# A change to a kernel

A Trainium2 kernel in Tile. Each change is traced through the code before it is run; then its result is given, and at the end why.

## The inputs

From the reference program:

~~~python
kernel_name = 'mk_gps_d2_gnn_r16_e8e491'
~~~

The reference program's inputs, by name, type and shape:

~~~text
x: float32 [625, 512]
src: int32 [10000]
dst: int32 [10000]
edge_type_2: int32 [10000]
L0_gnn_basis1: float32 [30, 512, 512]
L0_gnn_att1: float32 [2, 30]
L0_gnn_gate_w1: float32 [2, 512, 1]
L0_gnn_root1: float32 [512, 512]
L0_gnn_bias1: float32 [512]
L0_gnn_basis2: float32 [30, 512, 512]
L0_gnn_att2: float32 [2, 30]
L0_gnn_gate_w2: float32 [2, 512, 1]
L0_gnn_root2: float32 [512, 512]
L0_gnn_bias2: float32 [512]
L0_mix_kqv_w: float32 [512, 1536]
L0_mix_kqv_b: float32 [1536]
L0_mix_proj_w: float32 [512, 512]
L0_mix_proj_b: float32 [512]
L0_mix_n1_g: float32 [512]
L0_mix_n1_b: float32 [512]
L0_mix_n2_g: float32 [512]
L0_mix_n2_b: float32 [512]
L0_mix_mlp_w1: float32 [512, 512]
L0_mix_mlp_b1: float32 [512]
L0_mix_mlp_w2: float32 [512, 512]
L0_mix_mlp_b2: float32 [512]
L0_mix_w: float32 [256, 512]
L0_ffn_router_w: float32 [64, 512]
L0_ffn_w1: float32 [128, 512]
L0_ffn_b1: float32 [128]
L0_ffn_w2: float32 [512, 128]
L0_ffn_b2: float32 [512]
L1_gnn_norm1_g: float32 [512]
L1_gnn_norm1_b: float32 [512]
L1_gnn_norm2_g: float32 [512]
L1_gnn_norm2_b: float32 [512]
L1_gnn_W_conv: float32 [512, 512]
L1_gnn_b_conv: float32 [512]
L1_gnn_Wq: float32 [512, 512]
L1_gnn_Wk: float32 [512, 512]
L1_gnn_Wv: float32 [512, 512]
L1_gnn_Wo: float32 [512, 512]
L1_gnn_proj: float32 [256, 64]
L1_mix_w_qkv: float32 [1536, 512]
L1_mix_w_proj: float32 [512, 512]
L1_mix_b_proj: float32 [512]
L1_ffn_Wg: float32 [512, 8]
L1_ffn_bg: float32 [8]
L1_ffn_W1: float32 [8, 512, 2048]
L1_ffn_b1: float32 [8, 2048]
L1_ffn_W2: float32 [8, 2048, 512]
L1_ffn_b2: float32 [8, 512]
~~~

## The kernel

This version passes the check below. Parts that the changes do not touch are left out, as marked.

~~~python
from contextlib import ExitStack
import numpy as np
import concourse.bass as bass
import concourse.tile as tile
from concourse import mybir
from concourse.bass import ds
from concourse._compat import with_exitstack
F32 = mybir.dt.float32
F32R = mybir.dt.float32r
F16 = mybir.dt.float16
BF16 = mybir.dt.bfloat16
I32 = mybir.dt.int32
U32 = mybir.dt.uint32
AF = mybir.ActivationFunctionType
OP = mybir.AluOpType
AX = mybir.AxisListType
PSUM = bass.MemoryType.PSUM
N, D = 625, 512
TP, NT = 125, 5
FC, FW = 4, 628
HALF = 314
E = 10000
EP, ET = 125, 80
NB, NR = 30, 2
CAPT = 9
NKEY = 2 * NT
NS = NKEY * CAPT
OD1, OD2 = 320, 352
BLK = 8
@with_exitstack
def gps_kernel(ctx: ExitStack, tc: tile.TileContext, I: dict, out: bass.AP, dbg=None):
    nc = tc.nc
    V, S, G, T, Q = nc.vector, nc.scalar, nc.gpsimd, nc.tensor, nc.sync
    def dump(name, ap):
        if dbg is not None:
            dbg(tc, name, ap)
    cp = ctx.enter_context(tc.tile_pool(name="cp", bufs=1))
    big = ctx.enter_context(tc.tile_pool(name="big", bufs=1))
    sm = ctx.enter_context(tc.tile_pool(name="sm", bufs=2))
    dram = ctx.enter_context(tc.tile_pool(name="dram", bufs=1, space=bass.MemoryType.DRAM))
    top = ExitStack()
    bp_ = []
    NF, NW, NBAS = 8, 8, 6
    def ftile(name, dt=F32):
        return big.tile([128, 2576], dt, tag="F", name=name, bufs=NF)
    def fm(t):
        return t[:, : FC * FW].rearrange("p (c n) -> p c n", c=FC)
    def tm(t):
        return t[:TP, : NT * D].rearrange("p (t d) -> p t d", t=NT)
    def wtile(name, dt=F32):
        return big.tile([128, 2048], dt, tag="W", name=name, bufs=NW)
    def w4(t):
        return t.rearrange("p (c o) -> p c o", c=FC)
    def f32(ap):
        return ap.bitcast(F32)
    jp = cp.tile([128, 128], I32, name="jp")
    G.iota(jp, pattern=[[1, 128]], base=0, channel_multiplier=-1)
    ident = cp.tile([128, 128], F32, name="ident")
    V.tensor_scalar(ident, jp, 0.0, None, op0=OP.is_equal)
    tri = cp.tile([128, 128], BF16, name="tri")
    V.tensor_scalar(tri, jp, 0.0, None, op0=OP.is_gt)
    onesb = cp.tile([128, 128], BF16, name="onesb")
    V.memset(onesb, 1.0)
    ones_r = cp.tile([128, 128], F32R, name="ones_r")
    V.memset(f32(ones_r), 1.0)
    eps5, eps3 = 1e-5, 1e-3
    def colbias(name, n=FC):
        t = cp.tile([128, n], F32, name="c_" + name)
        Q.dma_start(t, I[name])
        return t
    def rowbias(name, tag="rb", src=None, bufs=1):
        a = I[name] if src is None else src
        t = sm.tile([128, D], F32, name="r_" + name, tag=tag, bufs=bufs)
        Q.dma_start(t[:TP], bass.AP(tensor=a.tensor, offset=a.offset, ap=[[0, TP], [1, D]]))
        return t[:TP]
    def split_w(raw, name, lo_eng=None):
        hi = wtile(name + "_hi", F32R)
        lo = wtile(name + "_lo", F32R)
        S.copy(hi, raw)
        (lo_eng or G).tensor_tensor(lo, raw, f32(hi), op=OP.subtract)
        return w4(hi), w4(lo)
    def load_w(src, name, scale=None, lo_eng=None):
        raw = wtile(name + "_raw")
        Q.dma_start(w4(raw), src.rearrange("(c p) o -> p c o", p=128))
        if scale is None:
            return split_w(raw, name, lo_eng)
        hi = wtile(name + "_hi", F32R)
        lo = wtile(name + "_lo", F32R)
        for c in range(FC):
            S.activation(w4(hi)[:, c], w4(raw)[:, c], AF.Copy, scale=scale[:, c : c + 1])
            V.scalar_tensor_tensor(w4(lo)[:, c], w4(raw)[:, c], scale[:, c : c + 1],
                                   f32(w4(hi)[:, c]), op0=OP.mult, op1=OP.subtract)
        return w4(hi), w4(lo)
    def rsqrt(var, eps, p, n):
        r = sm.tile([p, 4, n], F32, name="rsq", tag="rsq")
        ve, vh, y, t = (r[:, k] for k in range(4))
        V.tensor_scalar_add(ve, var, eps)
        V.tensor_single_scalar(t.bitcast(I32), ve.bitcast(I32), 1, op=OP.arith_shift_right)
        V.tensor_scalar(y.bitcast(I32), t.bitcast(I32), -1.0, float(0x5F3759DF), op0=OP.mult, op1=OP.add)
        V.tensor_scalar_mul(vh, ve, -0.5)
        for _ in range(3):
            V.tensor_tensor(t, y, y, op=OP.mult)
            V.tensor_tensor(t, t, vh, op=OP.mult)
            V.scalar_tensor_tensor(y, t, 1.5, y, op0=OP.add, op1=OP.mult)
        return y
    def layernorm(src, eps, dst):
        mv = sm.tile([TP, NT, 2], F32, name="ln_mv", tag="ln_mv")
        for t in range(NT):
            st = sm.tile([TP, 6], F32, name="ln_st", tag="ln_st")
            V.bn_stats(st, src[:, t])
            V.bn_aggr(mv[:, t], st)
        rs = rsqrt(mv[:, :, 1], eps, TP, NT)
        for t in range(NT):
            V.tensor_scalar(dst[:, t], src[:, t], mv[:, t, 0:1], rs[:, t : t + 1],
                            op0=OP.subtract, op1=OP.mult)
    def pad(t):
        V.memset(f32(t)[:, :, N:FW], 0.0)
    L = ExitStack()
    bp_.append(top.enter_context(tc.tile_pool(name="bas", bufs=1)))
    pp = L.enter_context(tc.tile_pool(name="pp", bufs=1, space=PSUM))
    def ps2(name):
        return pp.tile([128, 2, 512], F32, tag="mm", name=name, bufs=2)
    def ps1(name):
        return pp.tile([128, 512], F32, tag="b", name=name, bufs=3)
    def to_fm(src, name, full=None, split=True):
        if split:
            hi, lo = fm(ftile(name + "_hi", F32R)), fm(ftile(name + "_lo", F32R))
            pad(hi)
            pad(lo)
        if full is not None:
            pad(full)
        for t in range(NT):
# ... lines 133 to 136 left out
            if split:
                S.copy(hi[:, :, sl], ps[:, :, :TP])
                V.tensor_tensor(lo[:, :, sl], ps[:, :, :TP], f32(hi[:, :, sl]), op=OP.subtract)
            if full is not None:
                V.tensor_copy(full[:, :, sl], ps[:, :, :TP])
        return (hi, lo) if split else None
    def mm_fm(ps, pairs, m, first=True, last=True):
        n = len(pairs)
        for i, ((wh, wl), (xh, xl)) in enumerate(pairs):
            for c in range(FC):
                wm = slice(128 * m, 128 * m + 128)
                seq = [(wh, xh), (wh, xl), (wl, xh)]
                for j, (w, x) in enumerate(seq):
                    for h in range(2):
                        T.matmul(ps[:, h, :HALF], w[:, c, wm], x[:, c, HALF * h : HALF * h + HALF],
                                 start=first and i == 0 and c == 0 and j == 0,
                                 stop=last and i == n - 1 and c == FC - 1 and j == 2)
    def mm_tm(ps, pairs, t, ncols=512):
        n = len(pairs)
        for i, ((xh, xl), (wh, wl)) in enumerate(pairs):
            for c in range(FC):
                sl = slice(TP * t, TP * t + TP)
                seq = [(xh, wh), (xh, wl), (xl, wh)]
                for j, (x, w) in enumerate(seq):
                    T.matmul(ps, x[:, c, sl], w[:, c, :ncols], start=i == 0 and c == 0 and j == 0,
                             stop=i == n - 1 and c == FC - 1 and j == 2)
    def v2(ps):
        return ps[:, :, :HALF]
    def h2(ap):
        return ap.rearrange("p (h n) -> p h n", h=2)
# ... lines 167 to 170 left out
    for nm in ("src", "dst", "edge_type_2"):
        ti = sm.tile([EP, ET], I32, name="ei_" + nm, tag="ei", bufs=1)
        Q.dma_start(ti, I[nm].rearrange("(p t) -> p t", p=EP))
        tf = cp.tile([EP, ET], F32, name="ef_" + nm)
        V.tensor_copy(tf, ti)
        edges[nm] = tf
    bias1 = colbias("L0_gnn_bias1")
    n1g, n1b = colbias("L0_mix_n1_g"), colbias("L0_mix_n1_b")
# ... lines 179 to 187 left out
    for ly in (1, 2):
        a = I[f"L0_gnn_att{ly}"]
        t = cp.tile([128, NR, NB], F32, name=f"att{ly}")
        Q.dma_start(t, bass.AP(tensor=a.tensor, offset=a.offset, ap=[[0, 128], [NB, NR], [1, NB]]))
        b = cp.tile([120, 144], F32, name=f"attbd{ly}")
        V.memset(b, 0.0)
        for r in range(NR):
            for ic in range(4):
                k = 16 + r * 64 + ic * 16
                Q.dma_start(b[ic * NB : ic * NB + NB, k : k + 1], a[r].rearrange("(b o) -> b o", o=1))
        att[ly] = (t, b)
    xn_t = ftile("xn")
    xn = tm(xn_t)
    layernorm(tm(x_sb), eps5, xn)
    dump("xn", xn)
    AT = [cp.tile([128, NT, FW], F32R, name=f"AT{r}") for r in range(NR)]
    def build_adjacency():
        base = ftile("adj")
        off = [ET * NKEY]
        def carve(p, shape, dt, at=None):
            n = -(-int(np.prod(shape)) * (4 if dt in (F32, I32) else 2) // 4)
            o = off[0] if at is None else at
            if at is None:
                off[0] += n
            t = base[:p, o : o + n]
            t = t if dt == F32 else t.bitcast(dt)
            if len(shape) == 2:
                t = t.rearrange("p (a b) -> p a b", b=shape[1])
            return t
        srcf, dstf, tyf = edges["src"], edges["dst"], edges["edge_type_2"]
        for r in range(NR):
            V.memset(f32(AT[r])[:, :, N:FW], 0.0)
        io10 = carve(128, [NKEY], F32)
        G.iota(io10, pattern=[[1, NKEY]], base=0, channel_multiplier=0,
               allow_small_or_imprecise_dtypes=True)
        ioS = carve(128, [NS], F16)
        G.iota(ioS, pattern=[[1, NS]], base=0, channel_multiplier=0,
               allow_small_or_imprecise_dtypes=True)
        io128 = carve(128, [128], F16)
        G.iota(io128, pattern=[[1, 128]], base=0, channel_multiplier=0,
               allow_small_or_imprecise_dtypes=True)
        it = carve(EP, [ET], F32)
        V.tensor_scalar(it, srcf, float(TP), None, op0=OP.is_ge)
        for k in range(2, NT):
            V.scalar_tensor_tensor(it, srcf, float(TP * k), it, op0=OP.is_ge, op1=OP.add)
        il1 = carve(EP, [ET], F32)
        V.scalar_tensor_tensor(il1, it, -float(TP), srcf, op0=OP.mult, op1=OP.add)
        V.tensor_scalar_add(il1, il1, 1.0)
        j1 = carve(EP, [ET], F32)
        V.tensor_scalar_add(j1, dstf, 1.0)
        key = carve(EP, [ET], F32)
        V.scalar_tensor_tensor(key, tyf, float(NT), it, op0=OP.mult, op1=OP.add)
        oh = carve(EP, [ET, NKEY], BF16)
        V.tensor_tensor(oh, key.rearrange("p (t o) -> p t o", o=1).broadcast_to([EP, ET, NKEY]),
                        io10[:EP].rearrange("p (o k) -> p o k", o=1).broadcast_to([EP, ET, NKEY]),
                        op=OP.is_equal)
        pt = ps1("ab_tot")
        for k in range(NKEY):
            T.matmul(pt[:ET, k : k + 1], oh[:, :, k], onesb[:EP, 0:1], start=True, stop=True)
        totb = carve(ET, [NKEY], BF16)
        V.tensor_copy(totb, pt[:ET, :NKEY])
        pv = carve(ET, [ET, NKEY], BF16)
        V.tensor_tensor(pv, tri[:ET, :ET].rearrange("p (t o) -> p t o", o=1).broadcast_to([ET, ET, NKEY]),
                        totb.rearrange("p (o k) -> p o k", o=1).broadcast_to([ET, ET, NKEY]),
                        op=OP.mult)
        rk = ps2("ab_rank")
        hw = ET * NKEY // 2
        ohf = oh.rearrange("p t k -> p (t k)")
        pvf = pv.rearrange("p t k -> p (t k)")
        for h in range(2):
            T.matmul(rk[:EP, h, :hw], tri[:EP, :EP], ohf[:, hw * h : hw * h + hw], start=True, stop=False)
            T.matmul(rk[:EP, h, :hw], onesb[:ET, :EP], pvf[:, hw * h : hw * h + hw], start=False, stop=True)
        prod = carve(EP, [ET, NKEY], F32, at=0)
        pf = prod.rearrange("p t k -> p (t k)")
        V.tensor_tensor(pf.rearrange("p (h n) -> p h n", h=2), rk[:EP, :, :hw],
                        ohf.rearrange("p (h n) -> p h n", h=2), op=OP.mult)
        pos = carve(EP, [ET], F32)
        V.tensor_reduce(pos, prod, axis=AX.X, op=OP.add)
        pc = ps1("ab_cnt")
        T.matmul(pc[:, :NKEY], onesb[:ET, :], totb, start=True, stop=True)
        cm = carve(128, [1], F32)
        V.tensor_reduce(cm, pc[:, :NKEY], axis=AX.X, op=OP.max)
        flag = cp.tile([128, 1], I32, name="flag")
        V.tensor_copy(flag, cm)
        posi = carve(EP, [ET], I32)
        V.tensor_copy(posi, pos)
        V.tensor_single_scalar(posi, posi, 7, op=OP.arith_shift_right)
        hi = carve(EP, [ET], F32)
        V.tensor_copy(hi, posi)
        slo = carve(EP, [ET], F32)
        V.scalar_tensor_tensor(slo, hi, -128.0, pos, op0=OP.mult, op1=OP.add)
        shi = carve(EP, [ET], F32)
        V.scalar_tensor_tensor(shi, key, float(CAPT), hi, op0=OP.mult, op1=OP.add)
        ioN = carve(128, [N + 1], F16, at=2 * NS)[:, :N]
        G.iota(ioN, pattern=[[1, N]], base=1, channel_multiplier=0,
               allow_small_or_imprecise_dtypes=True)
        pp_ = ps1("ab_perm")
        for t in range(ET):
            sh = sm.tile([EP, 128 + 2 * NS], F16, name="sh", tag="U", bufs=2)
            so = sh[:, :128]
            V.tensor_scalar(so, io128[:EP], slo[:, t : t + 1], None, op0=OP.is_equal)
            hh = sh[:, 128:].rearrange("p (a s) -> p a s", a=2)
            V.tensor_scalar(hh[:, 0], ioS[:EP], shi[:, t : t + 1], il1[:, t : t + 1],
                            op0=OP.is_equal, op1=OP.mult)
            V.tensor_scalar(hh[:, 1], ioS[:EP], shi[:, t : t + 1], j1[:, t : t + 1],
                            op0=OP.is_equal, op1=OP.mult)
            T.matmul(pp_[:, : 2 * NS], so, sh[:, 128:],
                     start=t == 0, stop=t == ET - 1)
        srt = carve(128, [2, NS], F32, at=0)
        S.copy(srt.rearrange("p a s -> p (a s)"), pp_[:, : 2 * NS])
        for k in range(NKEY):
            r, i = divmod(k, NT)
            pa = ps2("ab_a")
            for s in range(CAPT):
                col = k * CAPT + s
                oo = sm.tile([128, N + TP], F16, name="oo", tag="T", bufs=3)
                oi = oo[:, N:]
                V.tensor_scalar(oi, ioN[:, :TP], srt[:, 0, col : col + 1], None, op0=OP.is_equal)
                oj = oo[:, :N]
                V.tensor_scalar(oj, ioN, srt[:, 1, col : col + 1], None, op0=OP.is_equal)
                for jt in range(NT):
                    b, q = divmod(jt, 4)
                    T.matmul(pa[:TP, b, TP * q : TP * q + TP], oj[:, TP * jt : TP * jt + TP], oi,
                             start=s == 0 and q == 0, stop=s == CAPT - 1, skip_group_check=True)
            dst = AT[r][:TP, :, TP * i : TP * i + TP]
            S.copy(dst[:, :4], pa[:TP, 0, : 4 * TP].rearrange("p (q n) -> p q n", q=4))
            S.copy(dst[:, 4], pa[:TP, 1, :TP])
        return flag
    flag = build_adjacency()
    ATf = [dram.tile([NT, TP, FW], F32, name=f"ATf{r}") for r in range(NR)]
    ASf = dram.tile([NT, TP, FW], F32, name="ASf")
    ALLE = (mybir.EngineType.PE, mybir.EngineType.Activation, mybir.EngineType.DVE, mybir.EngineType.Pool, mybir.EngineType.SP)
    def crowded():
        return nc.values_load(flag[0:1, 0:1], min_val=0, max_val=E) > CAPT * 128
    def dense_adjacency():
        iof = sm.tile([128, N], F32, name="iof", tag="T", bufs=3)
        G.iota(iof, pattern=[[1, N]], base=0, channel_multiplier=0, allow_small_or_imprecise_dtypes=True)
        zero = sm.tile([128, N + TP], F16, name="zero", tag="T", bufs=3)
        V.memset(zero, 0.0)
        ecol = {k: I[k].rearrange("(p t) -> p t", p=EP) for k in ("src", "dst", "edge_type_2")}
        def count(part, row, col, r, dst):
            ps = ps2("dn")
            for h in range(2):
                T.matmul(ps[:TP, h, :HALF], zero[:EP, :TP], zero[:EP, :HALF], start=True, stop=False, skip_group_check=True)
            with tc.For_i(0, ET) as t:
                ei = sm.tile([EP, 3], I32, name="dn_i", tag="rb", bufs=1)
                for k, nm in enumerate((row, col, "edge_type_2")):
                    Q.dma_start(ei[:, k : k + 1], ecol[nm][:, ds(t, 1)])
                ef = sm.tile([EP, 4], F32, name="dn_f", tag="gate")
                V.tensor_copy(ef[:, :3], ei)
                V.tensor_scalar_add(ef[:, 0:1], ef[:, 0:1], -float(TP * part))
                V.tensor_single_scalar(ef[:, 3:4], ef[:, 2:3], float(r) if r is not None else 0.0,
                                       op=OP.is_equal if r is not None else OP.is_ge)
                oh = sm.tile([EP, FW + TP], F16, name="dn_o", tag="U", bufs=2)
                V.memset(oh, 0.0)
                V.tensor_scalar(oh[:, FW:], iof[:EP, :TP], ef[:, 0:1], None, op0=OP.is_equal)
                V.tensor_scalar(oh[:, :N], iof[:EP], ef[:, 1:2], ef[:, 3:4], op0=OP.is_equal, op1=OP.mult)
                for h in range(2):
                    T.matmul(ps[:TP, h, :HALF], oh[:, FW:], oh[:, HALF * h : HALF * h + HALF],
                             start=False, stop=False, skip_group_check=True)
            o = sm.tile([TP, FW], F32, name="dn_out", tag="T", bufs=3)
            V.tensor_copy(h2(o), ps[:TP, :, :HALF])
            Q.dma_start(dst, o)
        for part in range(NT):
            for r in range(NR):
                count(part, "dst", "src", r, ATf[r][part])
            count(part, "src", "dst", None, ASf[part])
    dump("AT0", f32(AT[0][:TP]))
    dump("AT1", f32(AT[1][:TP]))
    def mix0():
# ... lines 358 to 362 left out
        for c in range(FC):
# ... lines 364 to 367 left out
            full = sm.tile([128, N], F32, name="hfull", tag="T", bufs=3)
# ... lines 369 to 373 left out
        wT = {}
        wraw = wtile("mixw_raw")
        ww = w4(wraw)[:, :, :256]
        Q.dma_start(ww, I["L0_mix_w"].rearrange("(c p) o -> p c o", p=128))
        wt = wtile("mixw", F32R).rearrange("p (a c o) -> p a c o", a=2, c=FC)
        S.copy(wt[:, 0], ww)
        G.tensor_tensor(wt[:, 1], ww, f32(wt[:, 0]), op=OP.subtract)
        wT = (wt[:, 0], wt[:, 1])
        half_c = cp.tile([128, 2], F32, name="half_c")
        V.memset(half_c, -0.5)
        def feature_side(which, off):
            W = load_w(I["L0_mix_kqv_w"][:, 512 * off : 512 * off + 512], "kqv%d" % off)
            xh, xl = fm(ftile(which + "T_hi", F32R)), fm(ftile(which + "T_lo", F32R))
            pxd = ps1(which + "_xd")
            for m in range(FC):
# ... lines 389 to 393 left out
                sq = sm.tile([128, FW], F32, name="sq", tag="T", bufs=3)
# ... lines 395 to 398 left out
            nxd = sm.tile([TP, 2 * NT], F32, name="nxd", tag="nxd")
# ... lines 400 to 406 left out
        for t, ps, nx in feature_side("k", 0):
            e = sm.tile([TP, 256], F32, name="kpe", tag="U", bufs=2)
# ... lines 409 to 413 left out
        for t, ps, nx in feature_side("q", 1):
            e = sm.tile([TP, 256], F32, name="kpe", tag="U", bufs=2)
# ... lines 416 to 422 left out
        VW = 514
# ... lines 424 to 427 left out
        W = load_w(I["L0_mix_kqv_w"][:, 1024:1536], "kqv2")
        vb = rowbias("L0_mix_kqv_b_v")
        for t in range(NT):
            ps = ps1("v")
            mm_tm(ps[:TP], [(hT, W)], t)
            vf = sm.tile([TP, D], F32, name="vf", tag="U", bufs=2)
# ... lines 434 to 452 left out
        for t in range(NT):
# ... lines 454 to 460 left out
            den = sm.tile([TP, 1], F32, name="den", tag="den")
# ... lines 462 to 466 left out
        W = load_w(I["L0_mix_proj_w"], "proj")
# ... lines 468 to 480 left out
        for c in range(FC):
# ... lines 482 to 485 left out
            full = sm.tile([128, N], F32, name="hfull", tag="T", bufs=3)
# ... lines 487 to 491 left out
        W = load_w(I["L0_mix_mlp_w1"], "mlp1")
        gT = (fm(ftile("gT_hi", F32R)), fm(ftile("gT_lo", F32R)))
        for m in range(FC):
            ps = ps2("mlp1")
            mm_fm(ps, [(W, yT)], m)
            full = sm.tile([128, FW], F32, name="gfull", tag="T", bufs=3)
# ... lines 498 to 500 left out
        W = load_w(I["L0_mix_mlp_w2"], "mlp2")
        b2 = rowbias("L0_mix_mlp_b2")
        for t in range(NT):
            ps = ps1("mlp2")
            mm_tm(ps[:TP], [(gT, W)], t)
            G.tensor_tensor(y2[:, t], y2[:, t], b2, op=OP.add)
            xr = sm.tile([TP, D], F32, name="xr", tag="U", bufs=2)
            Q.dma_start(xr, I["x"][TP * t : TP * t + TP])
            G.tensor_tensor(y2[:, t], y2[:, t], xr, op=OP.add)
            V.tensor_tensor(y2[:, t], y2[:, t], ps[:TP], op=OP.add)
        return y2
    xmix = mix0()
    dump("xmix", xmix)
    def relation_weights(ly, od):
        n = D - od
        at, abd = att[ly]
        raws = [w4(wtile(f"w{ly}_{r}")) for r in range(NR)]
        bd, bp = I[f"basisd{ly}"], I[f"basisp{ly}"]
        for b in range(NB):
            for hf in range(2):
                bt = bp_[0].tile([128, 2, od], F32, tag="B", name="bas", bufs=NBAS)
                Q.dma_start(bt, bd[b, hf])
                for r in range(NR):
                    o = raws[r][:, 2 * hf : 2 * hf + 2, :od]
                    if b == 0:
                        V.tensor_scalar(o, bt, at[:, r, b : b + 1], None, op0=OP.mult)
                    else:
                        V.scalar_tensor_tensor(o, bt, at[:, r, b : b + 1], o, op0=OP.mult, op1=OP.add)
        for blk in range(BLK if n else 0):
            ps = pp.tile([128, 512], F32, tag="cb", name="comb", bufs=1)
            for hf in range(4):
                bt = bp_[0].tile([120, 4, n], F32, tag="B", name="basp", bufs=NBAS)
                Q.dma_start(bt, bp[blk, hf])
                for g in range(4):
                    gg = hf * 4 + g
                    T.matmul(ps[:, :n], abd[:, 16 - gg : 144 - gg], bt[:, g], start=gg == 0, stop=gg == 15)
            for r in range(NR):
                p0 = 64 * (blk % 2)
                S.copy(raws[r][p0 : p0 + 64, blk // 2, od:], ps[64 * r : 64 * r + 64, :n])
        return raws
    def gates(gw, XT, name):
        ps = ps2(name)
        mm_fm(ps, [(gw, XT)], 0)
        gs = sm.tile([2, FW], F32, name=name + "_s", tag="T", bufs=3)
        S.activation(h2(gs), ps[:2, :, :HALF], AF.Sigmoid)
        pt = ps1(name + "_t")
        for t in range(NT):
            T.transpose(pt[:TP, 2 * t : 2 * t + 2], gs[:, TP * t : TP * t + TP], ident[:2, :2])
        g = sm.tile([TP, NT, NR], F32, name=name, tag="gate")
        V.tensor_copy(g.rearrange("p t r -> p (t r)"), pt[:TP, : NT * NR])
        return g
    gate_w = {}
    for ly in (1, 2):
        raw = sm.tile([128, FC, NR], F32, name="gwraw", tag="gwraw")
        Q.dma_start(raw, I[f"gate{ly}"])
        t = cp.tile([128, 2, FC, 2], F32R, name=f"gw{ly}")
        S.copy(t[:, 0], raw)
        V.tensor_tensor(t[:, 1], raw, f32(t[:, 0]), op=OP.subtract)
        gate_w[ly] = t
    def gate_stationary(ly):
        wt = wtile("gate", F32R)
        V.memset(f32(wt[:, :1024]), 0.0)
        v = wt[:, :1024].rearrange("p (a c o) -> p a c o", a=2, c=FC)
        for a in range(2):
            V.tensor_copy(v[:, a, :, :NR], f32(gate_w[ly][:, a]))
        return v[:, 0], v[:, 1]
    def aggregate_dense(src_d, g, r, z):
        for m in range(FC):
            ps = ps2("zd")
            for t in range(NT):
                y = sm.tile([TP, 128], F32, name="yd", tag="U", bufs=2)
                Q.dma_start(y, src_d[:, t, 128 * m : 128 * m + 128])
                V.tensor_scalar(y, y, g[:, t, r : r + 1], None, op0=OP.mult)
                a = sm.tile([TP, FW], F32, name="ad", tag="T", bufs=3)
                Q.dma_start(a, ATf[r][t])
                for h in range(2):
                    T.matmul(ps[:, h, :HALF], y, a[:, HALF * h : HALF * h + HALF], start=t == 0, stop=t == NT - 1)
            S.copy(h2(z[0][:, m]), v2(ps))
            V.tensor_tensor(h2(z[1][:, m]), v2(ps), h2(f32(z[0][:, m])), op=OP.subtract)
    def aggregate(ysrc, g, r, ly):
        yh, yl = ftile("yg_hi", F32R), ftile("yg_lo", F32R)
        yh, yl = tm(yh), tm(yl)
# ... lines 583 to 596 left out
            V.tensor_tensor(h2(zl[:, m]), v2(ps), h2(f32(zh[:, m])), op=OP.subtract)
        return zh, zl
    xm_d = dram.tile([TP, NT, D], F32, name="xm_d")
    Q.dma_start(xm_d, xmix)
    raws = relation_weights(1, OD1)
    xT = to_fm(xn, "xnT")
    g = gates(gate_stationary(1), xT, "gate1")
    xn_d = dram.tile([TP, NT, D], F32, name="xn_d")
    Q.dma_start(xn_d, xn)
    Z = [aggregate(xn, g, r, 1) for r in range(NR)]
    with tc.If(crowded()):
        dense_adjacency()
        for r in range(NR):
            aggregate_dense(xn_d, g, r, Z[r])
    Wr = [split_w(raws[r].rearrange("p c o -> p (c o)"), f"w1_{r}") for r in range(NR)]
    Wroot = load_w(I["L0_gnn_root1"], "root1")
    h1T = fm(ftile("h1T"))
    for m in range(FC):
        ps = ps2("h1")
        mm_fm(ps, [(Wroot, xT), (Wr[0], Z[0]), (Wr[1], Z[1])], m)
        S.activation(h2(h1T[:, m]), v2(ps), AF.Relu, bias=bias1[:, m : m + 1])
    raws = relation_weights(2, OD2)
    hT = (fm(ftile("h1T_hi", F32R)), fm(ftile("h1T_lo", F32R)))
    for m in range(FC):
        S.copy(hT[0][:, m], h1T[:, m])
        V.tensor_tensor(hT[1][:, m], h1T[:, m], f32(hT[0][:, m]), op=OP.subtract)
    h1 = tm(ftile("h1"))
    for t in range(NT):
        ps = ps1("h1t")
        for c in range(FC):
            T.transpose(ps[:TP, 128 * c : 128 * c + 128], h1T[:, c, TP * t : TP * t + TP], ident)
        S.copy(h1[:, t], ps[:TP])
    dump("h1", h1)
    g = gates(gate_stationary(2), hT, "gate2")
    h1_d = dram.tile([TP, NT, D], F32, name="h1_d")
    Q.dma_start(h1_d, h1)
    Z = [aggregate(h1, g, r, 2) for r in range(NR)]
    with tc.If(crowded()):
        for r in range(NR):
            aggregate_dense(h1_d, g, r, Z[r])
    Wr = [split_w(raws[r].rearrange("p c o -> p (c o)"), f"w2_{r}") for r in range(NR)]
    Wroot = load_w(I["L0_gnn_root2"], "root2")
    x1 = tm(ftile("x1"))
    Q.dma_start(x1, xm_d)
    bias2 = rowbias("L0_gnn_bias2")
    for t in range(NT):
        ps = ps1("x1")
        mm_tm(ps[:TP], [(hT, Wroot), (Z[0], Wr[0]), (Z[1], Wr[1])], t)
        G.tensor_tensor(x1[:, t], x1[:, t], bias2, op=OP.add)
        V.tensor_tensor(x1[:, t], x1[:, t], ps[:TP], op=OP.add)
    dump("x1", x1)
    def ffn0(x1):
        lx = ftile("ln2")
        layernorm(x1, eps5, tm(lx))
        xT = to_fm(tm(lx), "x1T")
        raw = wtile("f0raw")
        rw = raw[:, :1024].rearrange("p (a c o) -> p a c o", a=2, c=FC)
        for k in range(2):
            Q.dma_start(rw[:, 0, :, 64 * k : 64 * k + 64], I["L0_ffn_router_w"].rearrange("(c p) o -> p c o", p=128))
        Q.dma_start(rw[:, 1], I["L0_ffn_w1"].rearrange("(c p) o -> p c o", p=128))
        Q.dma_start(raw[:, 1024:1536], I["L0_ffn_w2"])
        hi, lo = wtile("f0hi", F32R), wtile("f0lo", F32R)
        S.copy(hi[:, :1536], raw[:, :1536])
        G.tensor_tensor(lo[:, :1536], raw[:, :1536], f32(hi[:, :1536]), op=OP.subtract)
# ... lines 661 to 663 left out
        lg = sm.tile([64, FW], F32, name="lg", tag="T", bufs=3)
# ... lines 665 to 667 left out
        full = sm.tile([128, FW], F32, name="f0full", tag="T", bufs=3)
        S.activation(h2(full), v2(ps), AF.Gelu, bias=fb1)
# ... lines 670 to 675 left out
        rb = ftile("route")
        r3 = [rb[:TP, 320 * k : 320 * k + 320].rearrange("p (t e) -> p t e", t=NT) for k in range(6)]
        pr, oh, mk, pm, io64, _ = r3
        ptv = pt[:TP, :320].rearrange("p (t e) -> p t e", t=NT)
        mx = sm.tile([TP, NT], F32, name="mx", tag="mx")
        V.tensor_reduce(mx, ptv, axis=AX.X, op=OP.max)
        V.tensor_tensor(pr, ptv, mx.rearrange("p (t o) -> p t o", o=1).broadcast_to([TP, NT, 64]), op=OP.subtract)
        S.activation(pr, pr, AF.Exp)
        V.tensor_reduce(mx, pr, axis=AX.X, op=OP.add)
        V.reciprocal(mx, mx)
        V.tensor_tensor(pr, pr, mx.rearrange("p (t o) -> p t o", o=1).broadcast_to([TP, NT, 64]), op=OP.mult)
        ix = sm.tile([TP, NT, 8], U32, name="ix", tag="ix")
        for t in range(NT):
            m8 = sm.tile([TP, 8], F32, name="m8", tag="m8")
            V.max(m8, pr[:, t])
            V.max_index(ix[:, t], m8, pr[:, t])
        ixf = sm.tile([TP, NT, 2], F32, name="ixf", tag="ixf")
        V.tensor_copy(ixf, ix[:, :, :2])
        G.iota(io64, pattern=[[0, NT], [1, 64]], base=0, channel_multiplier=0, allow_small_or_imprecise_dtypes=True)
        V.tensor_tensor(oh, io64, ixf[:, :, 0:1].broadcast_to([TP, NT, 64]), op=OP.is_equal)
        V.tensor_tensor(mk, io64, ixf[:, :, 1:2].broadcast_to([TP, NT, 64]), op=OP.is_equal)
        V.tensor_tensor(mk, mk, oh, op=OP.add)
        mb = sm.tile([TP, NT, 64], BF16, name="mb", tag="T", bufs=3)
        V.tensor_copy(mb, mk)
        V.tensor_tensor(pm, pr, mk, op=OP.mult)
# ... lines 701 to 708 left out
        gk = sm.tile([TP, NT], F32, name="gk", tag="gk")
        V.tensor_reduce(gk, pm, axis=AX.X, op=OP.add)
# ... lines 711 to 723 left out
    ex = ctx.enter_context(tc.tile_pool(name="ex", bufs=1))
    def xtile(name, dt=F32):
        return ex.tile([128, 2576], dt, tag="X", name=name, bufs=1)
    def bn_cols(src, g, name):
        mv = ex.tile([128, FC, 2], F32, name=name + "_mv", tag="bn_mv", bufs=2)
        for c in range(FC):
            st = ex.tile([128, 2, 6], F32, name="bn_st", tag="bn_st", bufs=2)
            V.bn_stats(st[:, 0], src[:, c, :512])
            V.bn_stats(st[:, 1], src[:, c, 512:N])
            V.bn_aggr(mv[:, c], st)
        y = rsqrt(mv[:, :, 1], eps5, 128, FC)
        sc = ex.tile([128, FC], F32, name=name + "_sc", tag="bn_sc", bufs=2)
        V.tensor_tensor(sc, y, g, op=OP.mult)
        return mv, sc
    def layer1(x2):
# ... lines 739 to 743 left out
        AS = AT[1]
# ... lines 745 to 751 left out
        ones_r = sm.tile([128, 128], F32R, name="ones_r", tag="U", bufs=2)
        V.memset(f32(ones_r), 1.0)
        ps = ps2("deg")
        for t in range(NT):
            for h in range(2):
                T.matmul(ps[:, h, :HALF], ones_r[:TP], AS[:TP, t, HALF * h : HALF * h + HALF],
                         start=t == 0, stop=t == NT - 1)
        rdeg = wtile("rdeg")[:, :FW]
        V.tensor_scalar_max(h2(rdeg), v2(ps), 1.0)
        V.reciprocal(rdeg, rdeg)
# ... lines 762 to 767 left out
        for t in range(NT):
# ... lines 769 to 772 left out
            V.tensor_tensor(xbl[:, t], ps[:TP], f32(xbh[:, t]), op=OP.subtract)
        Wc = load_w(I["L1_gnn_W_conv"], "wconv")
        ah, al = fm(ftile("agg_hi", F32R)), fm(ftile("agg_lo", F32R))
        for m in range(FC):
# ... lines 777 to 783 left out
            fl = sm.tile([128, FW], F32, name="agf", tag="T", bufs=3)
# ... lines 785 to 787 left out
        with tc.If(crowded()):
            onesf = sm.tile([128, 128], F32, name="onesf", tag="U", bufs=2)
            V.memset(onesf, 1.0)
            for m in range(-1, FC):
                ps = ps2("aggd")
                for t in range(NT):
                    a = sm.tile([TP, FW], F32, name="asd", tag="T", bufs=3)
# ... lines 795 to 803 left out
                else:
                    fl = sm.tile([128, FW], F32, name="agf", tag="T", bufs=3)
# ... lines 806 to 813 left out
        def raw_w(name):
            w = wtile(name)
            Q.dma_start(w4(w), I[name].rearrange("(c p) o -> p c o", p=128))
            return w4(w)
        sc4 = 64.0 ** -0.25
        pj = sm.tile([128, 256], F32, name="projT", tag="U", bufs=2)
        for k in range(2):
            Q.dma_start(pj[64 * k : 64 * k + 64], I["L1_gnn_proj"])
        hb = ex.tile([128, 2], F32, name="hb", tag="hb", bufs=1)
        V.memset(hb, 0.0)
        V.memset(hb[0:64, 0:1], 0.5)
        V.memset(hb[64:128, 1:2], 0.5)
        sa = wtile("att_small").rearrange("p (k c n) -> p k c n", k=4, c=FC)
        expu = {}
        for k, nm in enumerate(("Wq", "Wk")):
            W = raw_w("L1_gnn_" + nm)
            ps = ps1(nm).rearrange("p (c n) -> p c n", c=FC)
            for m in range(FC):
                for c in range(FC):
                    T.matmul(ps[:, m], W[:, c, 128 * m : 128 * m + 128], full[:, c, :128], start=c == 0, stop=c == FC - 1)
            tq, sq = sa[:, 2 * k], sa[:, 2 * k + 1]
            S.activation(tq, ps, AF.Copy, scale=sc4)
            S.activation(sq, tq, AF.Square)
            pd = ps1("diag")
            for c in range(FC):
                T.matmul(pd[:, 2 * c : 2 * c + 2], sq[:, c], hb, start=True, stop=True)
            dg = ex.tile([128, 8], F32, name="dg", tag="dg", bufs=2)
            V.tensor_copy(dg, pd[:, :8])
            eu = wtile("expu" + nm).rearrange("p (h m) -> p h m", h=8)
            expu[nm] = eu
            for hg in range(2):
                pu = ps2("u")
                puv = pu.rearrange("p b (h m) -> p (b h) m", m=256)
                for hh in range(4):
                    h = 4 * hg + hh
                    po = 64 * (h % 2)
                    T.matmul(puv[:, 2 * (hh % 2) + hh // 2], tq[po : po + 64, h // 2], pj[po : po + 64], start=True, stop=True)
                mx = ex.tile([128, 4], F32, name="umax", tag="umax", bufs=2)
                V.tensor_reduce(mx, puv, axis=AX.X, op=OP.max)
                if nm == "Wk":
                    pt = ps1("kmaxT")
                    T.transpose(pt[:4, :128], mx, ident)
                    m1 = ex.tile([4, 1], F32, name="kmax1", tag="kmax1", bufs=2)
                    V.tensor_reduce(m1, pt[:4, :128], axis=AX.X, op=OP.max)
                    dgm = ex.tile([4, 4 + 128], F32, name="kmaxd", tag="kmaxd", bufs=2)
                    V.tensor_scalar(dgm[:, :4], ident[:4, :4], m1, None, op0=OP.mult)
                    V.memset(dgm[:, 4:], 1.0)
                    pb = ps1("kmaxB")
                    T.matmul(pb[:, :4], dgm[:, 4:], dgm[:, :4], start=True, stop=True)
                    V.tensor_copy(mx, pb[:, :4])
                nb = ex.tile([128, 4], F32, name="unb", tag="unb", bufs=2)
                V.scalar_tensor_tensor(nb.rearrange("p (b k) -> p b k", b=2), mx.rearrange("p (b k) -> p b k", b=2), -1.0,
                                       dg[:, 4 * hg : 4 * hg + 4].rearrange("p (k b) -> p b k", b=2),
                                       op0=OP.mult, op1=OP.subtract)
                for hh in range(4):
                    q = 2 * (hh % 2) + hh // 2
                    S.activation(eu[:, 4 * hg + hh], puv[:, q], AF.Exp, bias=nb[:, q : q + 1])
                ev = eu[:, 4 * hg : 4 * hg + 4]
                V.tensor_scalar(ev, ev, 1.0 / 16, 1e-6, op0=OP.mult, op1=OP.add)
        W = raw_w("L1_gnn_Wv")
# ... lines 874 to 876 left out
        av = sm.tile([128, 8, 65], F32, name="av", tag="T", bufs=3)
        V.memset(av[:, :, 64:65], 1.0)
        S.copy(av[:, :, :64], ps.rearrange("p (h d) -> p h d", h=8))
        kv = wtile("att_kv")[:, : 2 * 8 * 65].rearrange("p (m h d) -> p m h d", m=2, h=8)
        for mc in range(2):
            ps = ps2("akv")
            for h in range(8):
                T.matmul(ps[:, h // 4, 65 * (h % 4) : 65 * (h % 4) + 65],
                         expu["Wk"][:, h, 128 * mc : 128 * mc + 128], av[:, h], start=True, stop=True)
            for b in range(2):
                S.copy(kv[:, mc, 4 * b : 4 * b + 4], ps[:, b, :260].rearrange("p (h d) -> p h d", h=4))
        qT = wtile("att_qT").rearrange("p (k n) -> p k n", n=128)
        for b in range(4):
            pt = ps1("qfT").rearrange("p (k n) -> p k n", n=128)
            for k in range(4):
                h, mc = divmod(4 * b + k, 2)
                T.transpose(pt[:, k], expu["Wq"][:, h, 128 * mc : 128 * mc + 128], ident)
            (V.tensor_copy if b % 2 else S.copy)(qT[:, 4 * b : 4 * b + 4], pt)
        ps = ps2("attn")
# ... lines 896 to 899 left out
        at = sm.tile([128, 8, 64], F32, name="attn", tag="T", bufs=3)
        for b in range(2):
            pv = ps[:, b, :260].rearrange("p (h d) -> p h d", h=4)
            z = ex.tile([128, 4, 1], F32, name="z", tag="az", bufs=2)
            V.tensor_scalar_add(z, pv[:, :, 64:65], 1e-6)
            V.reciprocal(z, z)
            V.tensor_tensor(at[:, 4 * b : 4 * b + 4], pv[:, :, :64], z.broadcast_to([128, 4, 64]), op=OP.mult)
        pt = ps1("attnT").rearrange("p (c n) -> p c n", c=FC)
        atf = at.rearrange("p h d -> p (h d)")
        for c in range(FC):
            T.transpose(pt[:, c], atf[:, 128 * c : 128 * c + 128], ident)
        atT = sm.tile([128, FC, 128], F32, name="attnT", tag="T", bufs=3)
        S.copy(atT, pt)
        W = raw_w("L1_gnn_Wo")
# ... lines 914 to 917 left out
        ao = sm.tile([128, FC, 128], F32, name="ao", tag="U", bufs=2)
# ... lines 919 to 927 left out
        def phi(dst, ps, view, p):
            e = sm.tile([128, FW], F32, name="phi", tag="T", bufs=3)[:p]
            e = h2(e) if view else e[:, :D]
            S.activation(e, ps, AF.Exp)
            V.tensor_scalar_min(e, e, 1.0)
            V.scalar_tensor_tensor(dst, ps, 0.0, e, op0=OP.max, op1=OP.add)
        wqkv = I["L1_mix_w_qkv"]
        W = load_w(wqkv[:, 512:1024], "mk")
# ... lines 936 to 940 left out
        W = load_w(wqkv[:, 1024:], "mv")
# ... lines 942 to 946 left out
        W = load_w(wqkv[:, :512], "mq")
# ... lines 948 to 957 left out
        bd = sm.tile([128, FC, 128], F32, name="bd", tag="U", bufs=2)
# ... lines 959 to 969 left out
        W = load_w(I["L1_mix_w_proj"], "mproj")
        bb = ex.tile([128, FC], F32, name="bb", tag="bb", bufs=2)
        V.tensor_tensor(bb, bproj, b2n, op=OP.add)
# ... lines 973 to 990 left out
    raw = ex.tile([128, FC, 8], F32, name="wg", tag="wg", bufs=1)
    Q.dma_start(raw, I["Wg"])
    bgc = ex.tile([8, 1], F32, name="bg", tag="bg", bufs=1)
    Q.dma_start(bgc, I["bg"])
    wt = wtile("wgp", F32R)
    V.memset(f32(wt[:, :1024]), 0.0)
    wv = wt[:, :1024].rearrange("p (a c o) -> p a c o", a=2, c=FC)
# ... lines 998 to 1001 left out
    lg = sm.tile([8, FW], F32, name="lg1", tag="T", bufs=3)
# ... lines 1003 to 1006 left out
    rt = sm.tile([TP, 8, NT, 8], F32, name="rt", tag="U", bufs=2)
    lgt, m8, oh1, oh2, cmb, io8 = (rt[:, k] for k in range(6))
    V.tensor_copy(lgt, pt[:TP, :40].rearrange("p (t e) -> p t e", t=NT))
    ix = sm.tile([TP, NT, 8], U32, name="ix", tag="ix")
# ... lines 1011 to 1013 left out
    ixf = sm.tile([TP, NT, 2], F32, name="ixf", tag="ixf")
    V.tensor_copy(ixf, ix[:, :, :2])
    G.iota(io8, pattern=[[0, NT], [1, 8]], base=0, channel_multiplier=0, allow_small_or_imprecise_dtypes=True)
    V.tensor_tensor(oh1, io8, ixf[:, :, 0:1].broadcast_to([TP, NT, 8]), op=OP.is_equal)
    V.tensor_tensor(oh2, io8, ixf[:, :, 1:2].broadcast_to([TP, NT, 8]), op=OP.is_equal)
    w12 = ex.tile([TP, 2, NT, 1], F32, name="w12", tag="w12", bufs=2)
    V.tensor_tensor(w12[:, 1], m8[:, :, 1:2], m8[:, :, 0:1], op=OP.subtract)
# ... lines 1021 to 1025 left out
    mb = ex.tile([TP, NT, 8], BF16, name="mb1", tag="mb1", bufs=1)
    V.tensor_tensor(mb, oh1, oh2, op=OP.add)
    V.tensor_tensor(oh2, oh2, w12[:, 1].broadcast_to([TP, NT, 8]), op=OP.mult)
    V.tensor_tensor(cmb, cmb, oh2, op=OP.add)
# ... lines 1030 to 1032 left out
    ky = ex.tile([128, 3, 8], F32, name="ky", tag="ky", bufs=1)
# ... lines 1034 to 1036 left out
    ei = ex.tile([TP, 8], U32, name="ei", tag="eidx", bufs=1)
    V.max_index(ei, ky[:TP, 1], ky[:TP, 0])
    ef = ex.tile([TP, 8], F32, name="ef", tag="ef", bufs=1)
    V.tensor_copy(ef, ei)
    eidx = ex.tile([TP, 8], I32, name="eidx", tag="eii", bufs=1)
    V.tensor_copy(eidx, ef)
    cs = ex.tile([TP, 8, NT], F32, name="cs", tag="cs", bufs=1)
    for p in range(8):
        V.tensor_scalar(oh1, io8, ef[:, p : p + 1], None, op0=OP.is_equal)
        V.tensor_tensor(oh1, oh1, cmb, op=OP.mult)
        V.tensor_reduce(cs[:, p], oh1, axis=AX.X, op=OP.add)
    na = ex.tile([TP, 2], I32, name="na", tag="na", bufs=1)
    nf = ex.tile([TP, 8], F32, name="nf", tag="nf", bufs=1)
    V.tensor_scalar(nf, ky[:TP, 1], 1.0, None, op0=OP.is_ge)
    V.tensor_reduce(ky[:TP, 2, 0:1], nf, axis=AX.X, op=OP.add)
    V.tensor_copy(na[:, 0:1], ky[:TP, 2, 0:1])
# ... lines 1053 to 1056 left out
    with tc.tile_pool(name="fy", bufs=1, space=PSUM) as fy:
        def expert(e, wts, b1, b2):
            ys = [fy.tile([128, 512], F32, tag="y", name=f"y{t}", bufs=5) for t in range(NT)]
            def hidden(f2):
                raw = wtile("fraw").rearrange("p (k w o) -> p k w o", k=2, w=2)
                for k in range(2):
                    Q.dma_start(raw[:, k, 0], I["W1"][ds(e, 1), 2 * f2 + k].rearrange("e p c j -> (e p) (c j)"))
                    Q.dma_start(raw[:, k, 1], I["W2"][ds(e, 1), 2 * f2 + k].rearrange("e p o -> (e p) o"))
                hi, lo = wtile("fhi", F32R), wtile("flo", F32R)
                S.copy(hi, raw.rearrange("p k w o -> p (k w o)"))
                G.tensor_tensor(lo, raw.rearrange("p k w o -> p (k w o)"), f32(hi), op=OP.subtract)
                return [w.rearrange("p (k w o) -> p k w o", k=2, w=2) for w in (hi, lo)]
            for f2 in range(8):
                hv, lv = hidden(f2)
                for k in range(2):
# ... lines 1072 to 1074 left out
                    ht = big.tile([128, 2576], F32R, tag="F", name="hT", bufs=NF)[:, : 2 * FW]
                    ht = ht.rearrange("p (a n) -> p a n", a=2)
                    for h in range(2):
                        hs = slice(HALF * h, HALF * h + HALF)
                        ps = fy.tile([128, 512], F32, tag="h", name="hps", bufs=3)
# ... lines 1080 to 1083 left out
                        fl = sm.tile([128, FW], F32, name="hfull", tag="T", bufs=3)[:, :HALF]
# ... lines 1085 to 1091 left out
            for t in range(NT):
                yb = sm.tile([TP, D], F32, name="yb", tag="U", bufs=2)
                V.tensor_tensor(yb, ys[t][:TP], b2, op=OP.add)
                V.scalar_tensor_tensor(x3[:, t], yb, wts[:, t : t + 1], x3[:, t], op0=OP.mult, op1=OP.add)
        def expert_bias(e):
            b1 = ex.tile([128, 16], F32, name="eb1", tag="eb1", bufs=2)
            Q.dma_start(b1, I["b1"][ds(e, 1)].rearrange("e p f -> (e p) f"))
            b2 = sm.tile([TP, D], F32, name="eb2", tag="rb", bufs=1)
            Q.dma_start(b2, I["L1_ffn_b2"][ds(e, 1)].broadcast_to([TP, D]))
            return b1, b2
# ... lines 1102 to 1105 left out
        cs_d = dram.tile([8, TP, NT], F32, name="cs_d")
        Q.dma_start(cs_d.rearrange("k p t -> p k t"), cs)
        ei_d = dram.tile([1, 8], I32, name="ei_d")
        Q.dma_start(ei_d, eidx[0:1])
        nact = nc.values_load(na[0:1, 0:1], min_val=0, max_val=8)
        with tc.For_i(2, nact) as p:
            cw = ex.tile([TP, NT], F32, name="cw", tag="cw", bufs=1)
            Q.dma_start(cw, cs_d[ds(p, 1)].rearrange("k p t -> (k p) t"))
            el = ex.tile([1, 1], I32, name="el", tag="el", bufs=1)
# ... lines 1115 to 1120 left out
def layout(inputs):
    a = {k: np.ascontiguousarray(v) for k, v in inputs.items()}
    o = {}
    def col(v):
        return np.ascontiguousarray(v.reshape(-1, 128).T)
    for k in ("x", "src", "dst", "edge_type_2", "L0_gnn_att1", "L0_gnn_att2", "L0_gnn_root1", "L0_gnn_root2",
              "L0_gnn_bias2", "L0_mix_kqv_w", "L0_mix_proj_w", "L0_mix_proj_b", "L0_mix_mlp_w1",
              "L0_mix_mlp_w2", "L0_mix_mlp_b2", "L0_ffn_b2", "L1_gnn_W_conv", "L1_gnn_Wq", "L1_gnn_Wk",
              "L1_gnn_Wv", "L1_gnn_Wo", "L1_ffn_b2"):
        o[k] = a[k]
    for k in ("L0_gnn_bias1", "L0_mix_n1_g", "L0_mix_n1_b", "L0_mix_n2_g", "L0_mix_n2_b", "L0_mix_mlp_b1",
              "L0_ffn_b1", "L1_gnn_norm1_g", "L1_gnn_norm1_b", "L1_gnn_norm2_g", "L1_gnn_norm2_b",
              "L1_gnn_b_conv", "L1_mix_b_proj"):
        o[k] = col(a[k])
    o["L0_mix_kqv_b_c"] = col(a["L0_mix_kqv_b"][:1024])
    o["L0_mix_kqv_b_v"] = a["L0_mix_kqv_b"][1024:].copy()
    for k in ("L0_mix_w", "L0_ffn_router_w", "L0_ffn_w1", "L0_ffn_w2", "L1_gnn_proj", "L1_mix_w_qkv", "L1_mix_w_proj"):
        o[k] = np.ascontiguousarray(a[k].T)
    for ly, od in ((1, OD1), (2, OD2)):
        b = a[f"L0_gnn_basis{ly}"]
        o[f"basisd{ly}"] = np.ascontiguousarray(
            b[:, :, :od].reshape(NB, 2, 2, 128, od).transpose(0, 1, 3, 2, 4))
        n = D - od
        o[f"basisp{ly}"] = np.ascontiguousarray(
            b[:, :, od:].reshape(NB, BLK, 4, 4, 4, n).transpose(1, 3, 2, 0, 4, 5).reshape(BLK, 4, 120, 4, n))
        g = a[f"L0_gnn_gate_w{ly}"].reshape(2, 4, 128)
        o[f"gate{ly}"] = np.ascontiguousarray(g.transpose(2, 1, 0))
    o["Wg"] = np.ascontiguousarray(a["L1_ffn_Wg"].reshape(4, 128, 8).transpose(1, 0, 2))
    o["bg"] = a["L1_ffn_bg"].reshape(8, 1).copy()
# ... lines 1150 to 1153 left out
def kernel(**inputs):
    import concourse.bacc as bacc
    from concourse.bass_utils import run_bass_kernel_spmd
    nc = bacc.Bacc("TRN2", target_bir_lowering=False, num_devices=1)
    arrays = {f"in_{k}": v for k, v in layout(inputs).items()}
    I = {k[3:]: nc.dram_tensor(k, v.shape, mybir.dt.from_np(v.dtype), kind="ExternalInput").ap()
         for k, v in arrays.items()}
    out = nc.dram_tensor("out_0", (N, D), F32, kind="ExternalOutput").ap()
    with tile.TileContext(nc) as tc:
        gps_kernel(tc, I, out)
    r = run_bass_kernel_spmd(nc, [arrays], core_ids=[0])
    return r.results[0]["out_0"]
~~~

## The check

Each version is built for the chip and then run in the instruction-level simulator with its race detector on. The run must end, and the outputs must be finite and agree with the reference within bounds. A version can fail by a data race, a semaphore race, a deadlock, NaN or inf, wrong values, a read of memory that it has not written, or a refusal by the build. The simulator fills memory that was never written with NaN and refuses most reads of bytes that still belong to an earlier tile. Tile gives a tile its slot at its first write; tiles of one tag take their slots in the order in which the code first writes them, while other ready work may be reordered; a deadlock over slots is found when the kernel is built.

## Change 1, to the kernel above

~~~diff
--- before.py
+++ after.py
@@ -40,7 +40,7 @@
     dram = ctx.enter_context(tc.tile_pool(name="dram", bufs=1, space=bass.MemoryType.DRAM))
     top = ExitStack()
     bp_ = []
-    NF, NW, NBAS = 8, 8, 6
+    NF, NW, NBAS = 8, 6, 5
     def ftile(name, dt=F32):
         return big.tile([128, 2576], dt, tag="F", name=name, bufs=NF)
     def fm(t):
@@ -220,7 +220,7 @@
         io10 = carve(128, [NKEY], F32)
         G.iota(io10, pattern=[[1, NKEY]], base=0, channel_multiplier=0,
                allow_small_or_imprecise_dtypes=True)
-        ioS = carve(128, [NS], F16)
+        ioS = carve(128, [NS], F32)
         G.iota(ioS, pattern=[[1, NS]], base=0, channel_multiplier=0,
                allow_small_or_imprecise_dtypes=True)
         io128 = carve(128, [128], F16)
@@ -281,20 +281,20 @@
         ioN = carve(128, [N + 1], F16, at=2 * NS)[:, :N]
         G.iota(ioN, pattern=[[1, N]], base=1, channel_multiplier=0,
                allow_small_or_imprecise_dtypes=True)
+        pk = carve(EP, [2 * ET], F16)
+        pkv = pk.rearrange("p (t a) -> p t a", a=2)
+        V.tensor_copy(pkv[:, :, 0], il1)
+        V.tensor_copy(pkv[:, :, 1], j1)
+        pk = pk.bitcast(F32)
         pp_ = ps1("ab_perm")
         for t in range(ET):
             sh = sm.tile([EP, 128 + 2 * NS], F16, name="sh", tag="U", bufs=2)
-            so = sh[:, :128]
-            V.tensor_scalar(so, io128[:EP], slo[:, t : t + 1], None, op0=OP.is_equal)
-            hh = sh[:, 128:].rearrange("p (a s) -> p a s", a=2)
-            V.tensor_scalar(hh[:, 0], ioS[:EP], shi[:, t : t + 1], il1[:, t : t + 1],
+            V.tensor_scalar(sh[:, :128], io128[:EP], slo[:, t : t + 1], None, op0=OP.is_equal)
+            V.tensor_scalar(sh[:, 128:].bitcast(F32), ioS[:EP], shi[:, t : t + 1], pk[:, t : t + 1],
                             op0=OP.is_equal, op1=OP.mult)
-            V.tensor_scalar(hh[:, 1], ioS[:EP], shi[:, t : t + 1], j1[:, t : t + 1],
-                            op0=OP.is_equal, op1=OP.mult)
-            T.matmul(pp_[:, : 2 * NS], so, sh[:, 128:],
-                     start=t == 0, stop=t == ET - 1)
-        srt = carve(128, [2, NS], F32, at=0)
-        S.copy(srt.rearrange("p a s -> p (a s)"), pp_[:, : 2 * NS])
+            T.matmul(pp_[:, : 2 * NS], sh[:, :128], sh[:, 128:], start=t == 0, stop=t == ET - 1)
+        srt = carve(128, [NS, 2], F32, at=0)
+        S.copy(srt.rearrange("p s a -> p (s a)"), pp_[:, : 2 * NS])
         for k in range(NKEY):
             r, i = divmod(k, NT)
             pa = ps2("ab_a")
@@ -302,9 +302,9 @@
                 col = k * CAPT + s
                 oo = sm.tile([128, N + TP], F16, name="oo", tag="T", bufs=3)
                 oi = oo[:, N:]
-                V.tensor_scalar(oi, ioN[:, :TP], srt[:, 0, col : col + 1], None, op0=OP.is_equal)
+                V.tensor_scalar(oi, ioN[:, :TP], srt[:, col, 0:1], None, op0=OP.is_equal)
                 oj = oo[:, :N]
-                V.tensor_scalar(oj, ioN, srt[:, 1, col : col + 1], None, op0=OP.is_equal)
+                V.tensor_scalar(oj, ioN, srt[:, col, 1:2], None, op0=OP.is_equal)
                 for jt in range(NT):
                     b, q = divmod(jt, 4)
                     T.matmul(pa[:TP, b, TP * q : TP * q + TP], oj[:, TP * jt : TP * jt + TP], oi,
@@ -514,7 +514,7 @@
     def relation_weights(ly, od):
         n = D - od
         at, abd = att[ly]
-        raws = [w4(wtile(f"w{ly}_{r}")) for r in range(NR)]
+        raws = [w4(bp_[0].tile([128, 2048], F32, tag="R", name=f"w{ly}_{r}", bufs=2)) for r in range(NR)]
         bd, bp = I[f"basisd{ly}"], I[f"basisp{ly}"]
         for b in range(NB):
             for hf in range(2):
@@ -608,8 +608,8 @@
         dense_adjacency()
         for r in range(NR):
             aggregate_dense(xn_d, g, r, Z[r])
+    Wroot = load_w(I["L0_gnn_root1"], "root1")
     Wr = [split_w(raws[r].rearrange("p c o -> p (c o)"), f"w1_{r}") for r in range(NR)]
-    Wroot = load_w(I["L0_gnn_root1"], "root1")
     h1T = fm(ftile("h1T"))
     for m in range(FC):
         ps = ps2("h1")
@@ -634,8 +634,8 @@
     with tc.If(crowded()):
         for r in range(NR):
             aggregate_dense(h1_d, g, r, Z[r])
+    Wroot = load_w(I["L0_gnn_root2"], "root2")
     Wr = [split_w(raws[r].rearrange("p c o -> p (c o)"), f"w2_{r}") for r in range(NR)]
-    Wroot = load_w(I["L0_gnn_root2"], "root2")
     x1 = tm(ftile("x1"))
     Q.dma_start(x1, xm_d)
     bias2 = rowbias("L0_gnn_bias2")
@@ -825,6 +825,8 @@
         V.memset(hb[64:128, 1:2], 0.5)
         sa = wtile("att_small").rearrange("p (k c n) -> p k c n", k=4, c=FC)
         expu = {}
+        def ytile(name):
+            return ex.tile([128, 2048], F32, tag="Y", name=name, bufs=2)
         for k, nm in enumerate(("Wq", "Wk")):
             W = raw_w("L1_gnn_" + nm)
             ps = ps1(nm).rearrange("p (c n) -> p c n", c=FC)
@@ -839,7 +841,7 @@
                 T.matmul(pd[:, 2 * c : 2 * c + 2], sq[:, c], hb, start=True, stop=True)
             dg = ex.tile([128, 8], F32, name="dg", tag="dg", bufs=2)
             V.tensor_copy(dg, pd[:, :8])
-            eu = wtile("expu" + nm).rearrange("p (h m) -> p h m", h=8)
+            eu = ytile("expu" + nm).rearrange("p (h m) -> p h m", h=8)
             expu[nm] = eu
             for hg in range(2):
                 pu = ps2("u")
~~~

### Trace

1. The diff, hunk by hunk.
 - Constants: `NW` goes 8 to 6 (tag W, 8192 B a slot) and `NBAS` goes 6 to 5 (tag B in pool `bas`).
 - `ioS` becomes F32, so later `carve` offsets move inside the F tile `adj`.
 - Permutation loop: a new packed `pk` at the end of the carve; two V ops become one F32 op written through a bitcast of `sh`; `srt` becomes `[NS, 2]`.
 - One-hot loop: the reads of `srt` are reindexed.
 - `relation_weights`: `raws` move from tag W to a new tag R, 2 slots in `bas`.
 - Layers 1 and 2: `Wroot` loads before the `Wr` splits.
 - Attention: `ytile` gives a new tag Y with 2 slots in pool `ex`; `expuWq` and `expuWk` move there from W.

2. Does the carve still fit in 2576 words? `off` starts at 80*10 = 800. io10 ends at 810, ioS at 900 (90 words, formerly 45), io128 at 964, it 1044, il1 1124, j1 1204, key 1284. Then oh (400 words) ends at 1684, totb 1689, pv 2089, pos 2169, cm 2170, posi 2250, hi 2330, slo 2410, shi 2490. `pk` has 160 halves, 80 words, and ends at 2570. It fits by 6 words.
 The overlays hold too: `srt` covers 0..180 and `ioN` covers 180..493. Both lie inside the dead `prod` region 0..800, below every carve still in use.

3. Who writes `pk` before it is read? `V.tensor_copy(pkv[:, :, 0], il1)` fills the 80 even halves and `V.tensor_copy(pkv[:, :, 1], j1)` the 80 odd halves, on 125 partitions. After `pk.bitcast(F32)` there are 80 words, and column t holds edge t's pair. `EP` partitions are also all that the loop reads. The word start 2490 is a multiple of 4 bytes. Tile orders the writes against the later reads on the same tile, so the pipeline hazard that the Trainium skill gives for back-to-back Vector instructions has its wait.

4. Can the packed word be damaged by the FP32 arithmetic? il1 lies in 1..125 and j1 in 1..625, all exact in F16. With the odd half on top, the word's upper 16 bits are j1's F16 pattern: 0x3C00 for 1 and 0x60E2 for 625. The FP32 exponent fields are 0x3C00>>7 = 120 and 0x60E2>>7 = 193, so every word is a normal finite number whatever il1 puts in the low mantissa. `is_equal` gives 1.0 or 0.0; times 1.0 returns the same bits, and times 0.0 gives +0.0, which is two zero halves. The Trainium skill's Vector page states FP32 internal compute, so no mantissa bit is dropped. Input and output are both F32, so no conversion intervenes.
 The two pointer scalars, `shi` and `pk`, are both F32, as the skill's page requires of two scalars in one instruction.

5. Shapes in the loop. `sh[:, 128:]` is 180 halves starting at byte 256, and the row is 616 B. As F32 that is 90 words, equal to the 90 of `ioS`. Trip t=0 writes halves 0..127 and then 128..307, so the matmul reads 308 written halves. Trip 40 takes a slot of tag U whose earlier matmul has ended. Trip 79 reads `pk[:, 79:80]`, the last word. Word s holds halves 2s and 2s+1, so `pp_` column 2s+a receives value a of slot s. The accumulation flags are unchanged: start at t=0, stop at t=79, one group of 180 columns in one bank.

6. Does `srt` read the matching column? `carve(128, [NS, 2], F32, at=0)` splits with b=2, so `srt[:, col, 0:1]` is flat column 2*col, il1, and `srt[:, col, 1:2]` is j1. For k=0, s=0 that is columns 0 and 1; for k=9, s=8, col is 89, columns 178 and 179. oi compares with il1 and oj with j1, as before. An empty slot gives 0, which `ioN` starting at 1 never matches. Values are consistent.

7. Tag W with six slots: is a seventh needed while six are held? In `mix0` the printed lines hold `mixw` plus raw, hi, lo of one load, which is 4; the bodies of `feature_side` and some other lines are left out and are not guessed at. Layer 1 takes root raw, hi, lo (3), `w1_0` hi, lo (5), `w1_1` hi (6), and then `w1_1` lo. That seventh waits for root raw, whose readers are the `S.copy` and the G subtract, both issued earlier and dependent on nothing later. After that exactly six remain live: root hi/lo and four halves of `Wr`. The `gate` tile's last reader is the gate matmul, before these.
 Did the reorder matter? With the splits first, four halves and then root raw, hi, lo would be held: root lo, the seventh, would need root raw's slot, whose reader also feeds root lo. The new order has no such wait.
 Layer 2: `gate2` takes a slot after the layer 1 matmuls end, and the sequence repeats.

8. Other W users. Layer 1 of the second block: `rdeg` plus `wconv` raw, hi, lo is 4. Attention: Wq, `sa`, Wk, Wv, `att_kv`, `att_qT`, Wo; each raw weight dies at its own matmuls, `sa` dies after Wk's, and the printed peak is about 3 or 4. Mixer loads hold 3 at a time, as does an expert step with fraw, fhi, flo. `ffn0` is partly left out; its printed lines hold 3.

9. Tag R. `w1_0` and `w1_1` fill both slots. `w2_0`'s first write at b==0 needs the release of `w1_0`, whose last readers are in `split_w` of layer 1, earlier in the code. Every byte is written: V covers columns :od for all c, and S covers od: with `p0` 0 or 64 and `blk // 2` 0..3. `bas` is still open at the layer 2 split: the printed lines between the second `relation_weights` and that split contain no close. Tag B keeps one live `bt` at a time, so 5 slots suffice.

10. Tag Y. There are exactly two tiles, `expuWq` and `expuWk`, for two slots, each 8*256 = 2048 words. Neither needs a third. All eight heads are written by the Exp activations over hg = 0, 1, before the matmuls and transposes read them.

11. Space. While `bas` is open: W loses 16384 B, R adds 16384, B loses one slot of 3072 B (`[120, 4, 192]`). The net is -3072.
 While `ex` is open: W loses 16384 and Y adds 16384, net 0, provided `bas` is closed by then; the close is in left-out lines. Test it on the passing version: F 82432, W 65536, AT 25120, about 20 KB in `cp` and `sm`, `bas` 18432 and `ex` at least 10304 come to about 222000 B, above the about 208 KiB that the Trainium skill gives as usable. The passing version therefore cannot hold both pools, and the sum is no larger than before in either phase.

12. Weighing. No printed line leads to a fault: the carve ends at 2570 of 2576, W peaks at six with a free release, and the packed words stay finite and exact. The riskiest new access is the F32 write into F16 `sh`, closed by the exponents of step 4; the second is the seventh W request, closed by root raw's earlier readers. What is left is W use in unseen lines. The forecast is a pass.

Verdict before the run: it passes the check (chance of passing: 84 in 100).

### Result

The version passed the check.

## Why change 1 passed

A near version deadlocked:

~~~text
DeadlockException: Deadlock detected!
Tile root1_lo_4154 (needed by I-4156, InstTensorTensor from kernel.py::80) is waiting for a slot of tag 'W' of pool 'big' (bufs=6); all of that tag's slots are held by root1_hi_4153, root1_raw_4151, w1_0_hi_4143, w1_0_lo_4144, w1_1_hi_4147, w1_1_lo_4148.
Tile r_L0_ffn_b2_5937 (needed by I-5938, InstDMACopy from kernel.py::74) is waiting for a slot of tag 'rb' of pool 'sm' (bufs=1); all of that tag's slots are held by r_L0_gnn_bias2_5541.
Tile h1_4306 (needed by I-4307, InstMatmult from kernel.py::151) is waiting for a slot of tag 'mm' of pool 'pp' (bufs=2); all of that tag's slots are held by h1_4158, h1_4232.
[cut]
~~~

From that version to this one:

~~~diff
--- before.py
+++ after.py
@@ -515,5 +515,5 @@
         n = D - od
         at, abd = att[ly]
-        raws = [w4(big.tile([128, 2048], F32, tag="R", name=f"w{ly}_{r}", bufs=2)) for r in range(NR)]
+        raws = [w4(bp_[0].tile([128, 2048], F32, tag="R", name=f"w{ly}_{r}", bufs=2)) for r in range(NR)]
         bd, bp = I[f"basisd{ly}"], I[f"basisp{ly}"]
         for b in range(NB):
@@ -609,6 +609,6 @@
         for r in range(NR):
             aggregate_dense(xn_d, g, r, Z[r])
+    Wroot = load_w(I["L0_gnn_root1"], "root1")
     Wr = [split_w(raws[r].rearrange("p c o -> p (c o)"), f"w1_{r}") for r in range(NR)]
-    Wroot = load_w(I["L0_gnn_root1"], "root1")
     h1T = fm(ftile("h1T"))
     for m in range(FC):
@@ -635,6 +635,6 @@
         for r in range(NR):
             aggregate_dense(h1_d, g, r, Z[r])
+    Wroot = load_w(I["L0_gnn_root2"], "root2")
     Wr = [split_w(raws[r].rearrange("p c o -> p (c o)"), f"w2_{r}") for r in range(NR)]
-    Wroot = load_w(I["L0_gnn_root2"], "root2")
     x1 = tm(ftile("x1"))
     Q.dma_start(x1, xm_d)
@@ -826,4 +826,6 @@
         sa = wtile("att_small").rearrange("p (k c n) -> p k c n", k=4, c=FC)
         expu = {}
+        def ytile(name):
+            return ex.tile([128, 2048], F32, tag="Y", name=name, bufs=2)
         for k, nm in enumerate(("Wq", "Wk")):
             W = raw_w("L1_gnn_" + nm)
@@ -840,5 +842,5 @@
             dg = ex.tile([128, 8], F32, name="dg", tag="dg", bufs=2)
             V.tensor_copy(dg, pd[:, :8])
-            eu = wtile("expu" + nm).rearrange("p (h m) -> p h m", h=8)
+            eu = ytile("expu" + nm).rearrange("p (h m) -> p h m", h=8)
             expu[nm] = eu
             for hg in range(2):
~~~

The tightest place is tag W with `NW` = 6 in layer 1. `Wroot` and the two `Wr` pairs need six tiles to stay live (root hi and lo, four halves) plus `root1_raw` for a while: seven tiles for six slots.

In the version that passed, `Wroot = load_w(I["L0_gnn_root1"], "root1")` stands before the splits. Root raw, hi and lo take three slots, `w1_0` two, `w1_1_hi` the sixth. The seventh, `w1_1_lo`, takes root raw's slot, whose readers, `S.copy(hi, raw)` and the subtract that writes `lo`, depend on nothing later.

The near version splits first. Its message lists the six holders: `w1_0_hi`, `w1_0_lo`, `w1_1_hi`, `w1_1_lo`, `root1_raw`, `root1_hi`. `root1_lo` waits, needed by I-4156, `InstTensorTensor`. That instruction is itself the last reader of `root1_raw`, and the four halves and `root1_hi` are kept for the `h1` matmuls, which need `root1_lo`. No slot can come free. The rule, slots released only after all accessors, is the builder's and shows in the message; with eight slots the old order fitted these seven tiles, because the two raws, then also in tag W, were released after their splits.

The raws' own place (tag R, two slots) is the same size in both versions; only its pool differs.

On a chip. No chip run of this version is shown, and a pass in the simulator leaves that open.

The trace in hindsight. The forecast was right. Step 7 decided it: it named the seventh W request and explained why the old order would block, which the near version's message confirms tile for tile. Step 4 is sound. Step 9's "Tag B keeps one live `bt` at a time" is false as worded: `bas` tiles rotate over five slots and several may be loaded ahead; one is the least needed, so the conclusion stands. Steps 7 and 8 rested partly on left-out lines (`feature_side`, `ffn0`), and step 11 on the unprinted close of `bas`; the pass settles these for the build.

To carry over. When a change cuts a tag's slots, count the tiles live together in each phase, and check that the tile waiting for a slot is not needed by the instruction whose completion would release one.
